# A change to a kernel

A Trainium2 kernel in raw Bass. Each change is traced through the code before it is run; then its result is given, and at the end why.

## The inputs

The reference program's inputs, by name, type and shape:

~~~text
x: float32 [64, 32, 512]
itok_B_0_15: int32 [64]
itok_B_6_15: int32 [64]
itok_Bx16_0_63: int32 [64, 16]
itok_B_207_1644: int32 [64]
L0_cond_weights: float32 [16, 32, 32]
L1_cond_base_weight: float32 [512, 512]
L1_cond_base_bias: float32 [512]
L1_cond_lora_A_w: float32 [32, 16, 512]
L1_cond_lora_B_w: float32 [32, 512, 16]
L2_cond_Wq: float32 [4096, 512]
L2_cond_Wk: float32 [1024, 512]
L2_cond_Wv: float32 [1024, 512]
L2_cond_Wo: float32 [512, 4096]
L2_cond_q_norm_w: float32 [128]
L2_cond_k_norm_w: float32 [128]
L2_cond_k_cache: float32 [64, 32, 8, 128]
L2_cond_v_cache: float32 [64, 32, 8, 128]
L3_cond_weights: float32 [16, 32, 32]
~~~

## The kernel

This version passes the check below. Parts that the changes do not touch are left out, as marked.

~~~python
from contextlib import ExitStack
import concourse.bass as bass
import numpy as np
from concourse import mybir
F32 = mybir.dt.float32
F32R = mybir.dt.float32r
I32 = mybir.dt.int32
ALU = mybir.AluOpType
ACT = mybir.ActivationFunctionType
B, C, T = 64, 32, 512
D, HQ, HK = 128, 32, 8
REP = HQ // HK
PAGES, PSIZE, NPP = 64, 32, 16
L = NPP * PSIZE
RANK, LORAS = 16, 32
CONDS = 16
P = 128
BT = P // C
NT = B // BT
HC = T // P
KW = (NPP + 1) * PSIZE
# ... lines 22 to 24 left out
UG = BT * HK
NU = B * HK
SPLIT_AT = 5
SPLIT_LAG = 4
FIRST_AT = {8: 0, 13: 1}
# ... lines 30 to 36 stand in the diff
NEG = -1e30
TWO_PI = 2.0 * np.pi
C1 = 6.28125
C2 = float(np.float32(1.93500518798828125e-3))
C3 = float(np.float32(TWO_PI - 6.28125 - 1.93500518798828125e-3))
ROUND = 1.5 * 2.0 ** 23
PI_IN = float(np.nextafter(np.float32(np.pi), np.float32(0)))
def ge(eng, sem, val):
    if not isinstance(val, int) or val > 0:
        eng.wait_ge(sem, val)
def build(nc, x, cond_row, id_row, bt_row, idx_pages, seq_tok, seq_all, w0, w3, wb, bias,
          lora_a, lora_b, wqk, wv, wo, qn, kn, kT_cache, v_cache, ident_c, iota_c, row_c, invf_c,
          hmask_c, out):
    ctx = ExitStack()
    with ctx:
        def sb(name, shape, dt=F32):
            return ctx.enter_context(nc.sbuf_tensor(name, shape, dt))
        def rounded(name, region_at, offset, n):
            return nc.alloc_sbuf_tensor_at(name, [P, n], F32R, offset=region_at + 4 * offset)
        def sem(name):
            return ctx.enter_context(nc.semaphore(name))
        qkT_d = nc.dram_tensor("qkT_d", (B, D, QKB, P), F32, kind="Internal").ap()
        v_d = nc.dram_tensor("v_d", (REP, NT * P, VB, D), F32, kind="Internal").ap()
        oT_d = nc.dram_tensor("oT_d", (NT, D, BT, T), F32, kind="Internal").ap()
        x2_d = nc.dram_tensor("x2_d", (NT, P, T), F32, kind="Internal").ap()
        atA = -(-nc.sbuf_base // 32) * 32
        regA = sb("regA", [P, HQ * T])
        x2T_hi, x2T_lo = (rounded(f"x2T_{part}", atA, i * HC * NT * P, HC * NT * P)[:, :].rearrange("p (c n) -> p c n", c=HC)
                          for i, part in enumerate(("hi", "lo")))
        WSZ = H2 * T
        wo_hi, wo_lo = (rounded(f"wo_{part}", atA, i * WSZ, WSZ)[:, :] for i, part in enumerate(("hi", "lo")))
        wo_raw = regA[:, WSZ:2 * WSZ]
        KSZ, VSZ, OSZ = (NPP + 1) * HK * PSIZE, 4 * HK * D, VB * D
        KV = KSZ + VSZ + OSZ
        atK = -(-nc.sbuf_base // 32) * 32
        regK = sb("regK", [P, 2 * KV])
        k_sb = [regK[:, i * KV:i * KV + KSZ].rearrange("p (s h t) -> p s h t", s=NPP + 1, h=HK) for i in range(2)]
# ... lines 74 to 77 left out
        o3_raw = [regK[:, KV + i * H2 * P:KV + (i + 1) * H2 * P] for i in range(2)]
        o3_parts = [rounded(f"o3_{part}", atK, KV + (2 + i) * H2 * P, H2 * P)[:, :] for i, part in enumerate(("hi", "lo"))]
        tabs = regK[:, KV:KV + 4 * NT * D].rearrange("p (k t d) -> p k t d", k=4, t=NT)
        at = [0]
        def inK(n):
            at[0] += n
            assert at[0] <= 2 * KV
            return regK[:, at[0] - n:at[0]]
        x2_sb = [inK(T) for _ in range(4)]
        wb_lo = rounded("wb_lo", atK, at[0], HC * T)[:, :]
        wb_sb = inK(HC * T)
        x_sb = [inK(T) for _ in range(4)]
        x1_sb = [inK(T) for _ in range(4)]
        x1T_sb = [inK(T) for _ in range(4)]
        bd0 = [inK(P) for _ in range(4)]
        a4 = [inK(BT * HC * RANK).rearrange("p (c n) -> p c n", c=HC) for _ in range(4)]
        b4 = [inK(T) for _ in range(4)]
        hT = [inK(P) for _ in range(4)]
# ... lines 96 to 102 stand in the diff
        def inC(n):
            at[0] += n
            assert at[0] <= CSZ
            return regC[:, at[0] - n:at[0]]
        def parts(name, n):
            at[0] += n
            assert at[0] <= CSZ
            return rounded(name, atC, at[0] - n, n)[:, :]
        w_hi = [parts(f"w_hi{i}", HC * T) for i in range(2)]
        w_raw = [regC[:, at[0] + i * HC * T:at[0] + (i + 1) * HC * T] for i in range(2)]
        w_lo = [parts(f"w_lo{i}", HC * T) for i in range(2)]
        t12 = [inC(T) for _ in range(4)]
# ... lines 115 to 118 left out
        qr_sb = [inC(T) for _ in range(4)]
        x1T_hi, x1T_lo = ([rounded(f"x1T_{part}{i}", atC, at[0] - 2 * T + (2 * k + i) * T, T)[:, :] for i in range(2)]
                          for k, part in enumerate(("hi", "lo")))
        st_sb = [inC(T) for _ in range(2)]
        sq_sb = inC(T)
        qn_sb = qr_sb[0].rearrange("p (k d) -> p k d", k=4)[:, 0:2, :]
        hmask = qr_sb[0][0:BT * RANK, 2 * P:3 * P]
        invf, seqi = qr_sb[0][:, 3 * P:3 * P + D // 2], qr_sb[0][:, 3 * P + D // 2:4 * P].bitcast(I32)
# ... lines 127 to 136 stand in the diff
        k_hi.append(parts("k_hi1", KW))
# ... lines 138 to 155 stand in the diff
        seqt = sb("seqt", [P, NT], I32)
        pos = sb("pos", [P, NT])
        seqf = sb("seqf", [P, B])
        HD = D // 2
        ang, turns, red = (regK[:, KV + (i + 4) * NT * HD:KV + (i + 5) * NT * HD] for i in range(3))
# ... lines 161 to 168 stand in the diff
        rstd = sb("rstd", [P, 4, 4])
        epsc = sb("epsc", [P, 1])
        nmx = sb("nmx", [P, 4])
        rs = sb("rs", [P, 4])
        rinv = sb("rinv", [P, 4])
        warm = sb("warm", [P, 2])
        hold = sb("hold", [P, 4])
        S = ctx.enter_context(nc.psum_tensor("S", [P, 1024], F32))
        oP = ctx.enter_context(nc.psum_tensor("oP", [P, 2048], F32))
        bank2 = [ctx.enter_context(nc.psum_tensor(f"bank{i}", [P, 512], F32)) for i in range(6, 8)]
        bank = [S[:, 0:512], S[:, 512:1024]] + [oP[:, i * 512:(i + 1) * 512] for i in range(4)] + [b[:, :] for b in bank2]
        pT, yP = bank[6], bank[7]
        S0 = 512 - 9 * PSIZE
        scores = S[:, S0:S0 + KW]
        o_heads = oP[:, :].rearrange("p (j q r s) -> p j q r s", j=4, q=4, s=C)[:, :, 0, :, :]
# ... lines 184 to 214 left out
        s_mask, s_qk, s_mx, s_exp, s_ri, s_p = (sem(f"s_{x}") for x in ("mask", "qk", "mx", "exp", "ri", "p"))
        s_ta, s_tb, s_evA, s_evB = sem("s_ta"), sem("s_tb"), sem("s_evA"), sem("s_evB")
        s_pv, s_po = sem("s_pv"), sem("s_po")
        s_ohi, s_oev, s_ost, s_ostst = sem("s_ohi"), sem("s_oev"), sem("s_ost"), sem("s_ostst")
        s_wo, s_x2r, s_x2y, s_x2yst = sem("s_wo"), sem("s_x2r"), sem("s_x2y"), sem("s_x2yst")
        s_o3 = [sem(f"s_o3{i}") for i in range(2)]
# ... lines 221 to 232 stand in the diff
            for dst, src in ((cond[:], cond_row), (ids, id_row)):
                sp.dma_start(dst, src).then_inc(s_ids, 16)
            sp.dma_start(w0_sb, w0).then_inc(s_w0, 16)
            def load_x(i, j):
                i, j, t = tile(i, j)
                sp.dma_start(x_sb[j], x[bass.ds(t, 1)].rearrange("a p n -> p (a n)")).then_inc(s_xin[j], 16)
            def load_b(i, j):
                i, j, t = tile(i, j)
                _, rows = nc.values_load_multi_w_load_instructions(
                    ids[0:1, bass.ds(t * BT, BT)], engines=SP, min_val=0, max_val=LORAS - 1)
                for b in range(BT):
                    sp.dma_start(b4[j][b * RANK:(b + 1) * RANK, :],
                                 lora_b[bass.ds(rows[b], 1)].rearrange("a r n -> r (a n)")).then_inc(s_bin[j], 16)
# ... lines 246 to 265 left out
            with sp.Fori(2, NT // 4) as i:
                for j in range(4):
                    sp.wait_ge(s_x1, i * 4 - 3 + j)
                    load_x(i, j)
# ... lines 270 to 276 stand in the diff
                for t in range(NT):
                    sp.wait_ge(s_vc, j * NT + t + 1)
                    sp.dma_start(v_d[:, t * P:(t + 1) * P, j, :].rearrange("r p d -> p r d"),
                                 st_sb[t % 2].rearrange("p (r d) -> p r d", r=REP)).then_inc(s_vst[t % 2], 16)
# ... lines 281 to 289 stand in the diff
            def load_own_k(b, par):
                sp.dma_start(k_sb[par][:, NPP, :, :].rearrange("p h t -> p (h t)"),
                             qkT_d[bass.ds(b, 1), :, HK:QKB, :].rearrange("a p e n -> p (a e n)")).then_inc(s_k[par], 16)
            def load_q(b, par):
                sp.dma_start(q_sb[par][:, :],
                             qkT_d[bass.ds(b, 1), :, 0:HK, :].rearrange("a p e n -> p (a e n)")).then_inc(s_q[par], 16)
            def load_own_v(b, par):
                for r in range(REP):
                    sp.dma_start(vo_sb[par][r * C:(r + 1) * C, :],
                                 v_d[r, bass.ds(b * C, C), :, :].rearrange("p j d -> p (j d)")).then_inc(s_vs[par], 16)
# ... lines 300 to 306 stand in the diff
                             st_sb[t % 2].rearrange("p (b n) -> p b n", b=BT)).then_inc(s_qst[t % 2], 16)
            with sp.Fori(0, (QKB - 2) // 2) as ee:
                for k in range(2):
                    e = ee * 2 + k
                    for t in range(NT):
                        store_qk(e, t)
                        if t == NT - LAG:
                            sp.dma_start(w_raw[k],
                                         wqk[bass.ds(e + 2, 1)].rearrange("a p c n -> p (a c n)")).then_inc(s_w, 16)
            for t in range(NT):
                store_qk(QKB - 2, t)
            for t in range(NT):
                store_qk(QKB - 1, t)
                if t == 2:
                    for j in range(2):
                        sp.wait_ge(s_vst[j], 16 * VB * NT // 2)
                    sp.wait_ge(s_qst[0], 16 * ((QKB - 1) * NT // 2 + 1))
                    load_own_k(0, 0)
# ... lines 325 to 338 stand in the diff
                        sp.wait_ge(s_qp, g * (2 * BT) + 2 * (k + 1))
# ... lines 340 to 346 stand in the diff
                    sp.dma_start(oT_d[bass.ds(g, 1), :, k, :].rearrange("a p n -> p (a n)"), o_st).then_inc(s_ostst, 16)
                    if last and k == 2:
                        sp.wait_ge(s_klo, NU - HK)
# ... lines 350 to 369 stand in the diff
                sp.dma_start(xy[i], x2_d[bass.ds(g, 1)].rearrange("a p n -> p (a n)")).then_inc(s_xy[i], 16)
            def store_out(g, i):
                sp.wait_ge(s_out, g + 1)
                sp.dma_start(out[bass.ds(g, 1)].rearrange("a p n -> p (a n)"), xy[i]).then_inc(s_outst, 16)
# ... lines 374 to 381 stand in the diff
            sp.wait_ge(s_o3lo, 1)
            load_o(2, 0)
# ... lines 384 to 390 left out
            with sp.Fori(0, NT // 2 - 2) as gg:
                for i in range(2):
                    turn_over(gg * 2 + i, i, True)
# ... lines 394 to 399 left out
        def _(pool):
# ... lines 401 to 403 left out
            def pick(i, j):
                ge(pool, s_hmm, i * 4 - 3 + j)
                _, rows = nc.values_load_multi_w_load_instructions(
                    ids[0:1, bass.ds(i * 16 + 4 * j, BT)], engines=PL, min_val=0, max_val=LORAS - 1)
                for b in range(BT):
                    nc.gpsimd.tensor_copy(a4[j][:, :, b * RANK:(b + 1) * RANK],
                                          la_sb[:, bass.ds(rows[b], 1), :].rearrange("p a (c r) -> p (a c) r", c=HC))\
# ... lines 411 to 413 left out
            with pool.Fori(1, NT // 4) as i:
# ... lines 415 to 419 left out
            def next_idx(b, k):
                nc.gpsimd.tensor_copy(idx[k][:], idx_all[:, bass.ds(b * 4, 4)]).then_inc(s_idx, 1)
            def gather_v(k, par, m):
                nc.gpsimd.indirect_dma_start(
                    out=v_sb[par][:, m, :], out_offset=None, in_=v_cache,
                    in_offset=bass.IndirectOffsetOnAxis(ap=idx[k][:, m:m + 1], axis=0)).then_inc(s_v[par], 16)
# ... lines 426 to 432 left out
            def add_halves(e, t):
# ... lines 434 to 436 left out
                for lo, hi in ((0, HD), (HD, 0)):
                    nc.gpsimd.tensor_tensor(qv[:, :, lo:lo + HD], t1_sb[t % 2][:, :, lo:lo + HD],
                                            t2_sb[t % 2][:, :, hi:hi + HD], ALU.add).then_inc(s_qr, 1)
# ... lines 440 to 444 left out
            def step(g, u):
                fixed = isinstance(g, int)
                k, m = (u - 10) // HK, (u - 10) % HK
                if m < 4 and not (fixed and not 2 <= g * BT + k + 2 < B):
                    if m == 0:
                        b = g * BT + (k + 2)
                        pool.wait_ge(s_idx, b + 1)
                        pool.wait_ge(s_po, g * (2 * BT) + 2 * (k + 1))
                        next_idx(b + 1, (k + 3) % 4)
                    gather_v((k + 2) % 4, k % 2, m)
# ... lines 455 to 467 left out
            pool.wait_ge(s_po, NU // 4)
# ... lines 469 to 471 left out
        def _(act):
            def pick(dst, table, tile, done):
                _, cs = nc.values_load_multi_w_load_instructions(
                    cond[0:1, bass.ds(tile * BT, BT)], engines=[mybir.EngineType.Activation], min_val=0, max_val=CONDS - 1)
                for b in range(BT):
                    at = slice(b * C, (b + 1) * C)
                    nc.scalar.copy(dst[at, at], table[at, bass.ds(cs[b], 1), :].rearrange("p a d -> p (a d)")).then_inc(done, 1)
            def x1_turned(i, j):
                i, j, t = tile(i, j)
                act.wait_ge(s_tx1, t + 1)
                nc.scalar.copy(x1T_sb[j], bank[4]).then_inc(s_x1T, 1)
                act.wait_ge(s_x1T, t + 1)
                nc.scalar.copy(x1T_hi[j % 2], x1T_sb[j]).then_inc(s_x1hi, 1)
# ... lines 485 to 487 left out
            def x2_turned(i, j):
# ... lines 489 to 492 left out
                act.dma_start(x2_d[bass.ds(t, 1)].rearrange("a p n -> p (a n)"), x2_sb[j]).then_inc(s_x2st[j], 16)
            def split_w(block, k, c):
                if c == 0:
                    act.wait_ge(s_w, 16 * block + 16)
                at = slice(c * T, (c + 1) * T)
                nc.scalar.copy(w_hi[k][:, at], w_raw[k][:, at]).then_inc(s_whi, 1)
# ... lines 499 to 520 left out
            for c in range(HC):
                nc.scalar.copy(wb_hi[:, c * T:(c + 1) * T], wb_sb[:, c * T:(c + 1) * T]).then_inc(s_wbhi, 1)
# ... lines 523 to 527 left out
            for j in range(VB):
                for t in range(NT):
# ... lines 530 to 532 left out
                    nc.scalar.copy(st_sb[t % 2], bank[t % 4]).then_inc(s_vc, 1)
# ... lines 534 to 539 left out
            def squares(e, t):
# ... lines 541 to 546 left out
                nc.scalar.activation(sd[:, t % 4, :], ss[:, t % 4, :], ACT.Sqrt, bias=epsc[:], scale=1.0 / D).then_inc(s_sd, 1)
            def evac(e, t):
                act.wait_ge(s_tq, e * NT + t + 1)
                ge(act, s_qst[t % 2], e * 128 + 16 * (t // 2))
                nc.scalar.copy(st_sb[t % 2].rearrange("p (b h s) -> p h b s", b=BT, h=4),
# ... lines 552 to 566 left out
            with act.Fori(0, QKB // 2 - 1) as ee:
                block_qk(ee * 2 + 1, 1)
                block_qk(ee * 2 + 2, 0)
            def split_k(n, u, pair):
# ... lines 571 to 573 left out
                ge(act, s_qk, n - 1)
                nc.scalar.copy(k_hi[u % 2].rearrange("p (s t) -> p s t", t=PSIZE), k_sb[b][:, :, h, :]).then_inc(s_khi, 1)
            def split_q(m, u, pair):
                b, h = u // HK % 2, u % HK
                if h == 0:
                    act.wait_ge(s_q[b], pair * 16 + 16)
                ge(act, s_qk, m * 4 - 4)
                nc.scalar.copy(q_hi[u // 4 % 2], q_sb[b][:, h * P:h * P + HW]).then_inc(s_qhi, 1)
            def exps(n, u):
                act.wait_ge(s_mx, n + 1)
# ... lines 584 to 598 stand in the diff
            def own_turned(g, u):
                act.wait_ge(s_tb, g * HK + u // 4)
                ge(act, s_po, g * HK + (u // 4 - 1))
                nc.scalar.copy(pTo_sb, pT[:, 0:P]).then_inc(s_evB, 1)
            def split_wo(half, h, raw):
                if h == 0:
# ... lines 605 to 611 stand in the diff
                    own_turned(g, u)
                if not (fixed and n + 1 >= NU):
                    exps(n + 1, u + 1)
                if not (fixed and n + 4 >= NU):
                    split_k(n + 4, u + 4, g * 2 + (u + 4) // (2 * HK))
                act.wait_ge(s_ta, n + 1)
# ... lines 618 to 626 stand in the diff
                if t in FIRST_AT:
                    if FIRST_AT[t] == 0:
                        split_q(0, 0, 0)
# ... lines 630 to 634 left out
                    split_k(2, 2, 0)
                evac(QKB - 1, t)
# ... lines 637 to 654 stand in the diff
                nc.scalar.copy(o3_hi[i].rearrange("p (r b s) -> p b r s", b=BT, s=C),
                               o3_raw[i].rearrange("p (b r s) -> p b r s", b=BT, s=C)).then_inc(s_o3hi, 1)
                ge(act, s_l3, g - 1)
# ... lines 658 to 663 stand in the diff
                split_wo(1, h, wo3_raw)
            high(1, 1)
            with act.Fori(1, NT // 2) as gg:
                for i in range(2):
                    high(gg * 2 + i, i)
        @block.vector
        def _(dve):
# ... lines 671 to 683 left out
            def own_rank(i, j):
                i, j, t = tile(i, j)
                dve.wait_ge(s_hmm, t + 1)
                nc.vector.tensor_tensor(hT[j][0:BT * RANK, :], bank[5][0:BT * RANK, 0:P], hmask, ALU.mult).then_inc(s_hT, 1)
            def add1(i, j):
                i, j, t = tile(i, j)
                dve.wait_ge(s_mm1, t + 1)
                ge(dve, s_x2st[j], i * 16)
                nc.vector.tensor_tensor(x2_sb[j], bank[2 + j % 2], x1_sb[j], ALU.add).then_inc(s_x2, 1)
            def x2_low(i, j):
                i, j, t = tile(i, j)
                at = bass.ds(t * P, P)
                dve.wait_ge(s_x2T, t + 1)
                nc.vector.tensor_tensor(x2T_lo[:, :, at], bank[6 + j % 2].rearrange("p (c n) -> p c n", c=HC),
                                        x2T_hi[:, :, at].bitcast(F32), ALU.subtract).then_inc(s_x2lo, 1)
            def split_w(block, k, c):
                dve.wait_ge(s_whi, block * HC + (c + 1))
                at = slice(c * T, (c + 1) * T)
# ... lines 702 to 707 left out
            def round1a(i, first, last):
                for j in range(4):
# ... lines 710 to 714 left out
                    if not (first and j == 0):
# ... lines 716 to 723 left out
            for c in range(HC):
                dve.wait_ge(s_wbhi, c + 1)
                at = slice(c * T, (c + 1) * T)
                nc.vector.tensor_tensor(wb_lo[:, at], wb_sb[:, at], wb_hi[:, at].bitcast(F32), ALU.subtract).then_inc(s_wblo, 1)
            dve.wait_ge(s_const, 32)
            round1a(0, True, False)
            with dve.Fori(1, NT // 4 - 1) as i:
# ... lines 731 to 733 left out
            dve.wait_ge(s_late, LATE)
# ... lines 735 to 737 left out
            link(nc.vector.tensor_tensor(a3, pos[:, :].unsqueeze(2).to_broadcast([P, NT, HD]),
                                         invf[:, :].unsqueeze(1).to_broadcast([P, NT, HD]), ALU.mult))
            for k, turn in ((0, 0.0), (1, 0.25)):
                link(nc.vector.tensor_scalar(red, ang, 1.0 / TWO_PI, turn, ALU.mult, ALU.add))
                link(nc.vector.tensor_scalar(turns, red, ROUND, None, ALU.add))
                link(nc.vector.tensor_scalar(turns, turns, ROUND, None, ALU.subtract))
                link(nc.vector.scalar_tensor_tensor(out=red, in0=turns, scalar=-C1, in1=ang, op0=ALU.mult, op1=ALU.add))
                link(nc.vector.scalar_tensor_tensor(out=red, in0=turns, scalar=-C2, in1=red, op0=ALU.mult, op1=ALU.add))
                link(nc.vector.scalar_tensor_tensor(out=red, in0=turns, scalar=-C3, in1=red, op0=ALU.mult, op1=ALU.add))
                link(nc.vector.tensor_scalar(red, red, turn * TWO_PI, PI_IN, ALU.add, ALU.min))
                nc.vector.tensor_scalar(trig[k], red, -PI_IN, None, ALU.max).then_inc(s_ang, 1)
# ... lines 749 to 756 stand in the diff
            dve.wait_ge(s_sin, 2)
            sin3, cos3 = (trig[k].rearrange("p (t f) -> p t f", t=NT) for k in range(2))
            for k in range(2):
                for half, sign in ((0, 1.0), (HD, -1.0)):
                    w = qn_sb[:, k, half:half + HD].unsqueeze(1).to_broadcast([P, NT, HD])
                    nc.vector.tensor_tensor(tabs[:, 2 * k, :, half:half + HD], cos3, w, ALU.mult)
                    last = nc.vector.scalar_tensor_tensor(out=tabs[:, 2 * k + 1, :, half:half + HD], in0=sin3, scalar=sign,
                                                          in1=w, op0=ALU.mult, op1=ALU.mult)
            link(last)
            nc.vector.memset(epsc[:], EPS).then_inc(s_tab, 1)
            def rotate(e, t, k):
# ... lines 768 to 770 left out
                ge(dve, s_qr, n * 2 - 2)
                dve.wait_ge(s_rstd, n + 1)
                for m, dst in ((0, t1_sb), (1, t2_sb)):
                    for h in range(4):
                        last = nc.vector.scalar_tensor_tensor(
                            out=dst[t % 2][:, h, :], in0=bank[t % 4][:, h * D:(h + 1) * D], scalar=rstd[:, t % 4, h:h + 1],
                            in1=tabs[:, 2 * k + m, t, :], op0=ALU.mult, op1=ALU.mult)
                last.then_inc(s_rot, 1)
            def block_qk(e, buf, table):
# ... lines 780 to 792 stand in the diff
                dve.wait_ge(s_khi, n + 1)
                lo, hi = (k[u % 2].rearrange("p (s t) -> p s t", t=PSIZE) for k in (k_lo, k_hi))
                nc.vector.tensor_tensor(lo, k_sb[b][:, :, h, :], hi.bitcast(F32), ALU.subtract).then_inc(s_klo, 1)
            def split_q(m, u):
                b, h, i = u // HK % 2, u % HK, u // 4 % 2
                dve.wait_ge(s_qhi, m + 1)
                nc.vector.tensor_tensor(q_lo[i], q_sb[b][:, h * P:h * P + HW], q_hi[i].bitcast(F32), ALU.subtract)\
                    .then_inc(s_qp, 1)
            def masked_max(n, u, b):
                if u % HK == 0:
                    dve.wait_ge(s_mask, b + 1)
# ... lines 804 to 810 stand in the diff
                nc.vector.reciprocal(rinv[:, u % 4:u % 4 + 1], rs[:, u % 4:u % 4 + 1]).then_inc(s_ri, 1)
            def normalise(n, u):
                dve.wait_ge(s_ri, n + 1)
# ... lines 814 to 833 stand in the diff
                    split_k(n + 3, u + 3)
                if not (fixed and n + 2 >= NU):
                    masked_max(n + 2, u + 2, g * BT + (u + 2) // HK)
# ... lines 837 to 849 stand in the diff
                block_qk(ee * 2 + 1, 1, 0)
# ... lines 851 to 856 left out
            split_k(2, 2)
# ... lines 858 to 877 stand in the diff
                                        o3_raw[i].rearrange("p (b r s) -> p b r s", b=BT, s=C),
                                        o3_hi[i].rearrange("p (r b s) -> p b r s", b=BT, s=C).bitcast(F32), ALU.subtract)\
# ... lines 880 to 889 left out
            for h in range(H2):
# ... lines 891 to 893 left out
            with dve.Fori(0, NT // 2 - 1) as gg:
                for i in range(2):
                    low(gg * 2 + (i + 2), i)
                    residual3(gg * 2 + (i + 1), 1 - i)
                    finish(gg * 2 + i, i)
# ... lines 899 to 902 left out
        def _(pe):
# ... lines 904 to 1010 left out
            def turn_p(g, u):
                n = g * UG + u
                pe.wait_ge(s_p, n + 1)
                if u % 4:
                    ge(pe, s_evA, n)
                else:
                    ge(pe, s_evB, g * HK + u // 4)
                transposes(pT, p_sb[u % 4]).then_inc(s_ta, 1)
            def turn_own(g, u):
                pe.wait_ge(s_evA, g * UG + u + 1)
                nc.tensor.transpose(pT[:, 0:P], po_sb[u // 4 % 2], ident[:]).then_inc(s_tb, 1)
            def values(g, u):
                n = g * UG + u
                b, j = u // HK % 2, u % 4
                if u % HK == 0:
                    pair = g * 2 + u // (2 * HK)
                    pe.wait_ge(s_v[b], pair * 64 + 64)
                    ge(pe, s_ost, g * BT + u // HK)
# ... lines 1029 to 1031 left out
                for m in range(4):
                    last = nc.tensor.matmul(oP[:, j * 512:j * 512 + P], v_sb[b][:, m, u % HK * D:(u % HK + 1) * D],
                                            pT_sb[u % 2][:, m * P:(m + 1) * P], start=(m == 0), stop=False)
                last.then_inc(s_pv, 1)
                if j == 3:
# ... lines 1037 to 1039 left out
                    at = u // 4 % 2 * D
                    for r in range(4):
                        rows = slice(r * C, (r + 1) * C)
                        last = nc.tensor.matmul(oP[:, r * 512:r * 512 + P], vo_sb[b][rows, at:at + D], pTo_sb[rows, :],
                                                start=False, stop=True)
                    last.then_inc(s_po, 1)
            def split_product(dst, o, w, h, first, last):
                rows, cols = slice(h * P, (h + 1) * P), slice(h * T, (h + 1) * T)
# ... lines 1048 to 1070 stand in the diff
                    values(g - 1, UG - 1)
                if u % 4 == 3:
                    turn_own(g, u)
# ... lines 1074 to 1077 left out
            with pe.Fori(0, QKB // 2 - 1) as ee:
                block_qk(ee * 2 + 1, 1, False)
                block_qk(ee * 2 + 2, 0, False)
            block_qk(QKB - 1, 1, True)
# ... lines 1082 to 1097 stand in the diff
                for h in range(H2):
                    if first:
                        pe.wait_ge(s_wolo, H2 + h + 1)
                    last = split_product(bank[i], (o3_hi[i], o3_lo[i]), (wo_hi, wo3_lo), h, h == 0, h == H2 - 1)
# ... lines 1102 to 1109 left out
            with pe.Fori(1, NT // 2) as gg:
                for i in range(2):
                    out_proj3(gg * 2 + i, i, False)
                    mix3(gg * 2 + (i - 1), 1 - i)
            mix3(NT - 1, 1)
def kernel(x, itok_B_0_15, itok_B_6_15, itok_Bx16_0_63, itok_B_207_1644, L0_cond_weights, L1_cond_base_weight,
# ... lines 1116 to 1119 left out
    def blocks(w, n):
        return np.asarray(w).reshape(n, T, HC, P).transpose(0, 3, 2, 1)
    bt = np.asarray(itok_Bx16_0_63)
    seq = np.asarray(itok_B_207_1644)
    of_row = np.arange(P) // C
    lora_a = np.asarray(L1_cond_lora_A_w).reshape(LORAS, RANK, HC, P).transpose(3, 0, 2, 1).reshape(P, LORAS, HC * RANK)
    arrays = {
# ... lines 1127 to 1133 stand in the diff
        "w0": np.tile(np.asarray(L0_cond_weights).transpose(1, 0, 2), (BT, 1, 1)),
        "w3": np.tile(np.asarray(L3_cond_weights).transpose(1, 0, 2), (BT, 1, 1)),
        "wb": np.asarray(L1_cond_base_weight).reshape(T, HC, P).transpose(2, 1, 0),
        "bias": np.asarray(L1_cond_base_bias).reshape(1, T),
        "lora_a": lora_a,
        "lora_b": np.asarray(L1_cond_lora_B_w).transpose(0, 2, 1),
        "wqk": np.concatenate([blocks(L2_cond_Wq, HK), blocks(L2_cond_Wk, HK // 4)]),
        "wv": blocks(L2_cond_Wv, VB),
        "wo": np.asarray(L2_cond_Wo).reshape(T, 2, H2, D).transpose(1, 3, 2, 0).reshape(2, D, H2 * T),
        "qn": np.repeat(np.asarray(L2_cond_q_norm_w).reshape(1, D), P, axis=0),
        "kn": np.repeat(np.asarray(L2_cond_k_norm_w).reshape(1, D), P, axis=0),
        "kT_cache": np.asarray(L2_cond_k_cache).transpose(0, 3, 2, 1).reshape(PAGES, D, HK * PSIZE),
        "v_cache": np.asarray(L2_cond_v_cache).reshape(PAGES * PSIZE, HK * D),
        "ident_c": np.eye(P, dtype=np.float32),
        "iota_c": np.tile(np.arange(L, dtype=np.float32), (P, 1)),
        "row_c": (np.arange(P) % C).astype(np.float32).reshape(P, 1),
        "invf_c": np.tile((1.0 / 10000.0 ** (np.arange(0, D, 2) / D)).astype(np.float32), (P, 1)),
        "hmask_c": np.repeat(np.repeat(np.eye(BT, dtype=np.float32), RANK, axis=0), C, axis=1),
    }
    arrays = {k: np.ascontiguousarray(v) for k, v in arrays.items()}
# ... lines 1154 to 1158 left out
    return np.asarray(r.results[0]["out"]).reshape(B, C, T)
~~~

## The check

Each version is built for the chip and then run in the instruction-level simulator with its race detector on. The run must end, and the outputs must be finite and agree with the reference within bounds. A version can fail by a data race, a semaphore race, a deadlock, NaN or inf, wrong values, a read of memory that it has not written, or a refusal by the build. The simulator fills memory that was never written with NaN and refuses most reads of bytes that still belong to an earlier tile. The race detector takes semaphore waits and drains, with what follows from them, as order. Queue order serves between TensorE's matmuls and transposes, except in the row-tile case below; on another engine it does not order a compute instruction's write after an earlier compute instruction's read, whatever the distance. It also counts as data races, when nothing orders them, two engines on one PSUM bank and 32-partition quadrant, reads included; two matmuls from different row tiles of one tiling mode into one bank and quadrant; and two Pool instructions in which different Q7 cores both read or both write the same 16 partitions, the cores being counted from each operand's start partition. A wait on an engine's compute instruction covers its earlier compute instructions. Most reads of SBUF or PSUM bytes last written under another tensor's name are refused, padding included.

## Change 1, to the kernel above

~~~diff
--- before.py
+++ after.py
@@ -30,7 +30,13 @@
 LAG = 3
 ROT = 24
 H2 = HQ // 2
-WO_AT = {UG - 2: 0, UG - 1: 2, 0: 4, 1: 6, 2: 8, 3: 11, 4: 14, 5: H2}
+SLOTS = 6
+WO_AT = {u: 3 if u in (1, 5, 9, 13) else 2 for u in (UG - 2, UG - 1, *range(20))}
+WO_FROM, at = {}, 0
+for u in WO_AT:
+    WO_FROM[u], at = at, at + WO_AT[u]
+assert at == 3 * H2
+WO_END = 21
 WO_SPLIT = 8
 SCALE = 1.0 / float(np.sqrt(D))
 EPS = 1e-6
@@ -96,7 +102,7 @@
         w0_sb = inK(CONDS * C).rearrange("p (k d) -> p k d", k=CONDS)
         la_sb = inK(LORAS * HC * RANK).rearrange("p (k n) -> p k n", k=LORAS)
         ids = inK(B)[0:1, :].bitcast(I32)
-        CSZ = 30 * T + 224
+        CSZ = 17120
         atC = -(-nc.sbuf_base // 32) * 32
         regC = sb("regC", [P, CSZ])
         at[0] = 0
@@ -127,10 +133,14 @@
         idxi = qr_sb[1][:, 0:B * 4].bitcast(I32)
         at[0] = 0
         q_sb = [inC(HK * P) for _ in range(2)]
-        oT_hi = parts("oT_hi", H2 * P)
+        w3_sb = q_sb[0][:, 0:CONDS * C].rearrange("p (k d) -> p k d", k=CONDS)
+        o_st = inC(T)
+        x2r = inC(T)
+        pT_sb = [inC(L) for _ in range(2)]
         q_hi, q_lo = [parts("q_hi0", HW)], [parts("q_lo0", HW)]
         k_hi = [parts("k_hi0", KW)]
         po_sb = [inC(P) for _ in range(2)]
+        pTo_sb = inC(P)
         assert at[0] <= 12 * T
         at[0] = 12 * T
         k_lo = [None, parts("k_lo1", KW)]
@@ -138,18 +148,14 @@
         q_hi.append(parts("q_hi1", HW))
         q_lo.append(parts("q_lo1", HW))
         p_next = [inC(KW) for _ in range(3)]
-        pT_sb = [inC(L) for _ in range(2)]
-        pTo_sb = inC(P)
-        o_st = inC(T)
-        x2r = inC(T)
-        oT_lo = parts("oT_lo", H2 * P)
-        assert at[0] <= CSZ - 2 * KW
-        at[0] = CSZ - 2 * KW
+        oT_hi, oT_lo = (parts(f"oT_{part}", SLOTS * H2 * C) for part in ("hi", "lo"))
+        assert at[0] >= 27 * T
         p_sb = [inC(KW)] + p_next
         k_lo[0] = parts("k_lo0", KW)
-        o3_hi, o3_lo = ((y, x) for x, y in zip((oT_hi, oT_lo), o3_parts))
+        assert at[0] == CSZ
+        o3_hi, o3_lo = ((y, x[:, 0:H2 * P]) for x, y in zip((oT_hi, oT_lo), o3_parts))
         xy = [o_st, x2r]
-        mask = [sb(f"mask{i}", [P, KW]) for i in range(2)]
+        mask = sb("mask", [P, KW])
         ident = sb("ident", [P, P])
         iota = sb("iota", [P, L])
         rowc = sb("rowc", [P, 1])
@@ -161,8 +167,8 @@
         idx_all = sb("idx_all", [P, (B + 1) * 4], I32)
         idx = [sb(f"idx{i}", [P, 4], I32) for i in range(4)]
         cond = sb("cond", [1, B], I32)
-        btab = sb("btab", [1, B * NPP], I32)
-        w3_sb = sb("w3_sb", [P, CONDS, C])
+        btab = sb("btab", [1, 2, BT * NPP], I32)
+        btab0 = sb("btab0", [1, 2 * NPP], I32)
         bd3 = [pT_sb[i][:, 0:P] for i in range(2)]
         ss = sb("ss", [P, 4, 4])
         sd = sb("sd", [P, 4, 4])
@@ -221,12 +227,16 @@
         s_xy = [sem(f"s_xy{i}") for i in range(2)]
         s_o3hi, s_o3lo, s_wo3, s_x3 = sem("s_o3hi"), sem("s_o3lo"), sem("s_wo3"), sem("s_x3")
         s_bd3 = [sem(f"s_bd3{i}") for i in range(2)]
+        s_bt, s_w3 = sem("s_bt"), sem("s_w3")
         s_l3, s_out, s_outst = sem("s_l3"), sem("s_out"), sem("s_outst")
-        LATE = 16 * 10
+        LATE = 16 * 9
         KLOAD = 16 * (NPP + 1)
         block = ctx.enter_context(nc.Block())
         def tile(i, j):
             return i + j // 4, j % 4, i * 4 + j
+        def slot_of(o, par, b):
+            k = 4 + b if par and b < 2 else b
+            return o.rearrange("p (j r n) -> p j r n", j=4, n=SLOTS * C)[:, :, :, k * C:(k + 1) * C]
         @block.sync
         def _(sp):
             SP = [mybir.EngineType.SP]
@@ -270,7 +280,7 @@
                     sp.wait_ge(s_mm1, i * 4 - 3 + j)
                     load_b(i, j)
             for dst, src in ((seqt[:], seq_tok), (invf, invf_c), (rowc[:], row_c), (qn_sb[:, 0, :], qn), (qn_sb[:, 1, :], kn),
-                             (btab[:], bt_row), (iota[:], iota_c), (seqi, seq_all), (idxi, idx_pages), (w3_sb[:], w3)):
+                             (btab0[:], bt_row[:, 0:2 * NPP]), (iota[:], iota_c), (seqi, seq_all), (idxi, idx_pages)):
                 sp.dma_start(dst, src).then_inc(s_late, 16)
             sp.wait_ge(s_late, LATE)
             for j in range(VB):
@@ -281,9 +291,11 @@
                 sp.wait_ge(s_vp, (j + 1) * NT)
                 sp.wait_ge(s_w, 16 * (2 + j))
                 sp.dma_start(w_raw[j], wqk[j].rearrange("p c n -> p (c n)")).then_inc(s_w, 16)
-            def load_pages(b, par, first=0, count=NPP):
-                _, pages = nc.values_load_multi_w_load_instructions(
-                    btab[0:1, bass.ds(b * NPP + first, count)], engines=SP, min_val=0, max_val=PAGES - 1)
+            def load_table(g, par, count):
+                sp.dma_start(btab[0:1, par, 0:count],
+                             bt_row[0:1, bass.ds(g * (BT * NPP) + 2 * NPP, count)]).then_inc(s_bt, 16)
+            def load_pages(table, par, first=0, count=NPP):
+                _, pages = nc.values_load_multi_w_load_instructions(table, engines=SP, min_val=0, max_val=PAGES - 1)
                 for n in range(count):
                     sp.dma_start(k_sb[par][:, first + n, :, :].rearrange("p h t -> p (h t)"),
                                  kT_cache[bass.ds(pages[n], 1)].rearrange("a p n -> p (a n)")).then_inc(s_k[par], 16)
@@ -300,7 +312,7 @@
             sp.wait_ge(s_x2T, NT)
             for j in range(4):
                 sp.wait_ge(s_x2st[j], 16 * (NT // 4))
-            load_pages(0, 0)
+            load_pages(btab0[0:1, 0:NPP], 0)
             def store_qk(e, t):
                 sp.wait_ge(s_qT, e * NT + t + 1)
                 sp.dma_start(qkT_d[t * BT:(t + 1) * BT, :, bass.ds(e, 1), :].rearrange("b p a n -> p b (a n)"),
@@ -325,14 +337,27 @@
                     load_q(0, 0)
                     load_own_v(0, 0)
                 if 4 <= t < 12:
-                    load_pages(1, 1, (t - 4) * 2, 2)
+                    load_pages(btab0[0:1, NPP + (t - 4) * 2:NPP + (t - 3) * 2], 1, (t - 4) * 2, 2)
             load_own_k(1, 1)
             load_q(1, 1)
             load_own_v(1, 1)
             for j in range(2):
                 sp.wait_ge(s_qst[j], 16 * QKB * NT // 2)
             sp.dma_start(wo_raw, wo[0]).then_inc(s_wo_in, 16)
-            def group(g, first, last):
+            def rows_of(g, par):
+                for i in range(2):
+                    a = (1 - i if par else i) * 2 * C
+                    yield x2r[i * 2 * C:(i + 1) * 2 * C, :], x2_d[bass.ds(g, 1), a:a + 2 * C].rearrange("a p n -> p (a n)")
+            def load_rows(g, par):
+                for here, there in rows_of(g, par):
+                    sp.dma_start(here, there).then_inc(s_x2r, 16)
+            def store_rows(g, par):
+                for here, there in rows_of(g, par):
+                    sp.dma_start(there, here).then_inc(s_x2yst, 16)
+            def group(g, par, first, last):
+                if not last:
+                    load_table(g + 1, 1 - par, BT * NPP)
+                sp.wait_ge(s_bt, g * 16 + 16)
                 for k in range(BT):
                     b = g * BT + (k + 2)
                     if not (last and k >= 2):
@@ -340,7 +365,7 @@
                         load_q(b, k % 2)
                         sp.wait_ge(s_klo, g * UG + HK * (k + 1))
                         load_own_k(b, k % 2)
-                        load_pages(b, k % 2)
+                        load_pages(btab[0:1, par, k * NPP:(k + 1) * NPP], k % 2)
                         sp.wait_ge(s_po, g * (2 * BT) + 2 * (k + 1))
                         load_own_v(b, k % 2)
                     sp.wait_ge(s_ost, g * BT + (k + 1))
@@ -350,20 +375,23 @@
                         sp.wait_ge(s_qp, (NU - HK) // 4)
                         sp.wait_ge(s_po, NU // 4 - 2)
                         sp.dma_start(wo3_raw, wo[1]).then_inc(s_wo_in, 16)
-                    if k == 0 and not first:
+                    if k == 2 and not first:
                         sp.wait_ge(s_x2y, g)
-                        sp.dma_start(x2_d[bass.ds(g - 1, 1)].rearrange("a p n -> p (a n)"), x2r).then_inc(s_x2yst, 16)
-                    if k == 1:
-                        ge(sp, s_x2yst, g * 16)
-                        sp.dma_start(x2r, x2_d[bass.ds(g, 1)].rearrange("a p n -> p (a n)")).then_inc(s_x2r, 16)
-            group(0, True, False)
-            with sp.Fori(1, NT - 1) as g:
-                group(g, False, False)
-            group(NT - 1, False, True)
+                        store_rows(g - 1, 1 - par)
+                    if k == 3:
+                        ge(sp, s_x2yst, g * 32)
+                        load_rows(g, par)
+            load_table(0, 0, BT * NPP)
+            group(0, 0, True, False)
+            with sp.Fori(0, NT // 2 - 1) as gg:
+                group(gg * 2 + 1, 1, False, False)
+                group(gg * 2 + 2, 0, False, False)
+            group(NT - 1, 1, False, True)
             sp.wait_ge(s_klo, NU)
             sp.wait_ge(s_qp, NU // 4)
             sp.wait_ge(s_po, NU // 4)
             sp.wait_ge(s_ostst, 16 * 3 * BT)
+            sp.dma_start(w3_sb, w3).then_inc(s_w3, 16)
             def load_o(g, i):
                 sp.dma_start(o3_raw[i], oT_d[bass.ds(g, 1)].rearrange("a p b n -> p (a b n)")).then_inc(s_o3[i], 16)
             def load_xy(g, i):
@@ -374,8 +402,8 @@
             for i in range(2):
                 load_o(i, i)
             sp.wait_ge(s_x2y, NT)
-            sp.dma_start(x2_d[NT - 1], x2r).then_inc(s_x2yst, 16)
-            sp.wait_ge(s_x2yst, 16 * NT)
+            store_rows(NT - 1, 1)
+            sp.wait_ge(s_x2yst, 32 * NT)
             for i in range(2):
                 load_xy(i, i)
             sp.wait_ge(s_ostst, 16 * B)
@@ -584,15 +612,14 @@
                 p = p_sb[u % 4]
                 nc.scalar.activation(p, p, ACT.Exp, bias=nmx[:, u % 4:u % 4 + 1],
                                      scale=-1.0, accum_out=rs[:, u % 4:u % 4 + 1]).then_inc(s_exp, 1)
-            def out_heads(g, u):
+            def out_heads(g, u, par):
                 q = (u - 4) // 4
                 act.wait_ge(s_po, g * HK + (q + 1))
                 if q % 2 == 0:
-                    if q == 0:
+                    b = q // 2
+                    if b == 2:
                         ge(act, s_wo, g)
-                    b = q // 2
-                    nc.scalar.copy(oT_hi.rearrange("p (j r n) -> p j r n", j=4, n=P)[:, :, :, b * C:(b + 1) * C],
-                                   o_heads).then_inc(s_ohi, 1)
+                    nc.scalar.copy(slot_of(oT_hi, par, b), o_heads).then_inc(s_ohi, 1)
                 else:
                     ge(act, s_ostst, g * (16 * BT) + 16 * (q // 2))
                     nc.scalar.copy(o_st.rearrange("p (j r s) -> p j r s", j=4, s=C), o_heads).then_inc(s_ost, 1)
@@ -605,7 +632,7 @@
                     act.wait_ge(s_wo_in, 16 * half + 16)
                 at = slice(h * T, (h + 1) * T)
                 nc.scalar.copy(wo_hi[:, at], raw[:, at]).then_inc(s_wohi, 1)
-            def step(g, u):
+            def step(g, u, par):
                 n = g * UG + u
                 fixed = isinstance(n, int)
                 if u % 4 == 0 and not (fixed and n == 0):
@@ -618,9 +645,9 @@
                 ge(act, s_pv, n - 1)
                 nc.scalar.copy(pT_sb[u % 2], pT).then_inc(s_evA, 1)
                 if u % 4 == 0 and not (fixed and n == 0):
-                    out_heads(g, u)
-                if u % 4 == 3 and not (fixed and n + 5 >= NU):
-                    split_q(g * (UG // 4) + (u // 4 + 2), u + 5, g * 2 + (u + 5) // (2 * HK))
+                    out_heads(g, u, par)
+                if u % 4 == 2 and not (fixed and n + 6 >= NU):
+                    split_q(g * (UG // 4) + (u // 4 + 2), u + 6, g * 2 + (u + 6) // (2 * HK))
             for t in range(NT):
                 if t + LAG < NT:
                     squares(QKB - 1, t + LAG)
@@ -637,18 +664,22 @@
             split_k(3, 3, 0)
             split_q(1, 4, 0)
             for u in range(ROT):
-                step(0, u)
+                step(0, u, 0)
                 if 0 <= u - WO_SPLIT < H2:
                     split_wo(0, u - WO_SPLIT, wo_raw)
-            with act.Fori(0, NT - 1) as g:
+            def group(g, par):
                 for u in range(ROT, UG):
-                    step(g, u)
+                    step(g, u, par)
                 for u in range(ROT):
-                    step(g + 1, u)
+                    step(g + 1, u, 1 - par)
+            with act.Fori(0, NT // 2 - 1) as gg:
+                group(gg * 2, 0)
+                group(gg * 2 + 1, 1)
+            group(NT - 2, 0)
             for u in range(ROT, UG):
-                step(NT - 1, u)
+                step(NT - 1, u, 1)
             own_turned(NT - 1, UG)
-            out_heads(NT - 1, UG)
+            out_heads(NT - 1, UG, 1)
             def high(g, i):
                 act.wait_ge(s_o3[i], (g - i) * 8 + 16)
                 ge(act, s_wo3, g - 1)
@@ -658,6 +689,7 @@
                 pick(bd3[i], w3_sb, g, s_bd3[i])
             act.wait_ge(s_late, LATE)
             act.wait_ge(s_zero3, 2)
+            act.wait_ge(s_w3, 16)
             high(0, 0)
             act.wait_ge(s_wo, NT)
             for h in range(H2):
@@ -749,8 +781,7 @@
                 dve.wait_ge(s_ang, k + 1)
             for c in range(HC):
                 split_w(VB, 0, c)
-            for i in range(2):
-                nc.vector.memset(mask[i][:, L:KW], 0.0)
+            nc.vector.memset(mask[:, L:KW], 0.0)
             nc.vector.tensor_copy(seqf[:], seqi)
             nc.vector.memset(idx_all[:, B * 4:], 0.0)
             nc.vector.tensor_scalar(idx_all[:, 0:B * 4], idxi, float(PSIZE), rowc[:], ALU.mult, ALU.add).then_inc(s_idx0, 1)
@@ -780,13 +811,13 @@
                 for t in range(NT):
                     rotate(e, t, table)
                     if buf is None and t == NT - 4:
-                        make_mask(0, 0)
+                        make_mask(0)
                         split_q(0, 0)
                         split_k(0, 0)
                     if 0 <= t - SPLIT_AT - SPLIT_LAG < HC and buf is not None:
                         split_w(e + (VB + 1), 1 - buf, t - SPLIT_AT - SPLIT_LAG)
-            def make_mask(b, par):
-                nc.vector.tensor_scalar(mask[par][:, 0:L], iota[:], seqf[:, bass.ds(b, 1)], NEG, ALU.is_ge, ALU.mult)\
+            def make_mask(b):
+                nc.vector.tensor_scalar(mask[:, 0:L], iota[:], seqf[:, bass.ds(b, 1)], NEG, ALU.is_ge, ALU.mult)\
                     .then_inc(s_mask, 1)
             def split_k(n, u):
                 b, h = u // HK % 2, u % HK
@@ -804,7 +835,7 @@
                 dve.wait_ge(s_qk, n + 1)
                 nc.vector.memset(hold[:, u % 4:u % 4 + 1], 0.0)
                 nc.vector.tensor_tensor_reduce(
-                    out=p_sb[u % 4], in0=scores, in1=mask[u // HK % 2][:], scale=-SCALE, scalar=3e38,
+                    out=p_sb[u % 4], in0=scores, in1=mask[:], scale=-SCALE, scalar=3e38,
                     op0=ALU.add, op1=ALU.min, accum_out=nmx[:, u % 4:u % 4 + 1]).then_inc(s_mx, 1)
             def inverse(n, u):
                 dve.wait_ge(s_exp, n + 1)
@@ -814,20 +845,19 @@
                 p, j = p_sb[u % 4], u % 4
                 nc.vector.tensor_scalar(po_sb[u // 4 % 2][:, j * C:(j + 1) * C], p[:, L:KW], rinv[:, j:j + 1], None, ALU.mult)
                 nc.vector.tensor_scalar(p[:, 0:L], p[:, 0:L], rinv[:, j:j + 1], None, ALU.mult).then_inc(s_p, 1)
-            def out_low(g, b):
+            def out_low(g, b, par):
                 dve.wait_ge(s_ohi, g * BT + (b + 1))
-                at = slice(b * C, (b + 1) * C)
-                lo, hi = (o.rearrange("p (j r n) -> p j r n", j=4, n=P)[:, :, :, at] for o in (oT_lo, oT_hi))
+                lo, hi = (slot_of(o, par, b) for o in (oT_lo, oT_hi))
                 nc.vector.tensor_tensor(lo, o_heads, hi.bitcast(F32), ALU.subtract).then_inc(s_oev, 1)
             def residual(g):
                 dve.wait_ge(s_wo, g + 1)
-                dve.wait_ge(s_x2r, g * 16 + 16)
+                dve.wait_ge(s_x2r, g * 32 + 32)
                 nc.vector.tensor_tensor(x2r, yP, x2r, ALU.add).then_inc(s_x2y, 1)
             def split_wo(half, h, lo, raw):
                 dve.wait_ge(s_wohi, half * H2 + h + 1)
                 at = slice(h * T, (h + 1) * T)
                 nc.vector.tensor_tensor(lo[:, at], raw[:, at], wo_hi[:, at].bitcast(F32), ALU.subtract).then_inc(s_wolo, 1)
-            def step(g, u, before):
+            def step(g, u, before, par):
                 n = g * UG + u
                 fixed = isinstance(n, int)
                 if not (fixed and n + 3 >= NU):
@@ -837,13 +867,13 @@
                 if not (fixed and n + 1 >= NU):
                     inverse(n + 1, u + 1)
                     normalise(n + 1, u + 1)
-                if u % HK == 3 and not (fixed and n + HK >= NU):
-                    make_mask(g * BT + (u // HK + 1), (u // HK + 1) % 2)
-                if u % 4 == 1 and not (fixed and n + 3 >= NU):
-                    split_q(g * (UG // 4) + (u // 4 + 1), u + 3)
+                if u % HK == 5 and not (fixed and n + 3 >= NU):
+                    make_mask(g * BT + (u // HK + 1))
+                if u % 4 == 3 and not (fixed and n + 5 >= NU):
+                    split_q(g * (UG // 4) + (u // 4 + 2), u + 5)
                 if u % HK == 4:
-                    out_low(g, u // HK)
-                if before is not None and u == 6:
+                    out_low(g, u // HK, par)
+                if before is not None and u == WO_END:
                     residual(before)
             block_qk(0, 0, 0)
             with dve.Fori(0, HK // 2 - 1) as ee:
@@ -858,20 +888,25 @@
             masked_max(1, 1, 0)
             inverse(0, 0)
             normalise(0, 0)
+            split_q(1, 4)
             for u in range(ROT):
                 if u == 4:
                     for j in range(2):
                         dve.wait_ge(s_qst[j], 16 * QKB * NT // 2)
-                step(0, u, None)
+                step(0, u, None, 0)
                 if 0 <= u - WO_SPLIT < H2:
                     split_wo(0, u - WO_SPLIT, wo_lo, wo_raw)
-            with dve.Fori(0, NT - 1) as g:
+            def group(g, par):
                 for u in range(ROT, UG):
-                    step(g, u, None)
+                    step(g, u, None, par)
                 for u in range(ROT):
-                    step(g + 1, u, g)
+                    step(g + 1, u, g, 1 - par)
+            with dve.Fori(0, NT // 2 - 1) as gg:
+                group(gg * 2, 0)
+                group(gg * 2 + 1, 1)
+            group(NT - 2, 0)
             for u in range(ROT, UG):
-                step(NT - 1, u, None)
+                step(NT - 1, u, None, 1)
             def low(g, i):
                 dve.wait_ge(s_o3hi, g + 1)
                 nc.vector.tensor_tensor(o3_lo[i].rearrange("p (r b s) -> p b r s", b=BT, s=C),
@@ -1048,23 +1083,26 @@
                 for m, (a, c) in enumerate(((0, 0), (0, 1), (1, 0))):
                     done = nc.tensor.matmul(dst, o[a][:, rows], w[c][:, cols], start=(first and m == 0), stop=(last and m == 2))
                 return done
-            def out_proj(g, h0, h1):
-                if h0 == 0:
+            def out_proj(g, par, first, count):
+                if first == 0:
                     pe.wait_ge(s_oev, g * BT + BT)
                     pe.wait_ge(s_wolo, H2)
-                for h in range(h0, h1):
-                    last = split_product(yP, (oT_hi, oT_lo), (wo_hi, wo_lo), h, h == 0, h == H2 - 1)
-                if h1 == H2:
+                for i in range(first, first + count):
+                    h, (a, w) = i // 3, ((oT_hi, wo_hi), (oT_hi, wo_lo), (oT_lo, wo_hi))[i % 3]
+                    at = (h * SLOTS + (2 if par else 0)) * C
+                    last = nc.tensor.matmul(yP, a[:, at:at + P], w[:, h * T:(h + 1) * T],
+                                            start=(i == 0), stop=(i == 3 * H2 - 1))
+                if first + count == 3 * H2:
                     last.then_inc(s_wo, 1)
-            def step(g, u, before):
+            def step(g, u, before, par):
                 n = g * UG + u
                 fixed = isinstance(n, int)
                 if not (fixed and n + 2 >= NU):
                     score(n + 2, u + 2, g * (UG // 4) + (u + 2) // 4)
                 turn_p(g, u)
                 of = g if u >= UG - 2 else before
-                if u in WO_AT and WO_AT[u] < H2 and of is not None:
-                    out_proj(of, WO_AT[u], WO_AT[(u + 1) % UG])
+                if u in WO_AT and of is not None:
+                    out_proj(of, par if of is g else 1 - par, WO_FROM[u], WO_AT[u])
                 if u > 0:
                     values(g, u - 1)
                 elif not (fixed and n == 0):
@@ -1082,16 +1120,20 @@
             score(1, 1, 0)
             pe.wait_ge(s_qT, QKB * NT)
             for u in range(ROT):
-                step(0, u, None)
-            with pe.Fori(0, NT - 1) as g:
+                step(0, u, None, 0)
+            def group(g, par):
                 for u in range(ROT, UG):
-                    step(g, u, None)
+                    step(g, u, None, par)
                 for u in range(ROT):
-                    step(g + 1, u, g)
+                    step(g + 1, u, g, 1 - par)
+            with pe.Fori(0, NT // 2 - 1) as gg:
+                group(gg * 2, 0)
+                group(gg * 2 + 1, 1)
+            group(NT - 2, 0)
             for u in range(ROT, UG):
-                step(NT - 1, u, None)
+                step(NT - 1, u, None, 1)
             values(NT - 1, UG - 1)
-            out_proj(NT - 1, WO_AT[0], H2)
+            out_proj(NT - 1, 1, WO_FROM[0], 3 * H2 - WO_FROM[0])
             def out_proj3(g, i, first):
                 pe.wait_ge(s_o3lo, g + 1)
                 ge(pe, s_x3, g - 1)
@@ -1127,7 +1169,7 @@
         "x": np.asarray(x).reshape(NT, P, T),
         "cond_row": np.asarray(itok_B_0_15).reshape(1, B),
         "id_row": np.asarray(itok_B_6_15).reshape(1, B),
-        "bt_row": bt.reshape(1, B * NPP),
+        "bt_row": np.concatenate([bt.reshape(1, B * NPP), bt.reshape(1, B * NPP)[:, 0:2 * NPP]], axis=1),
         "idx_pages": np.repeat(bt.reshape(B, 4, 4).transpose(2, 0, 1).reshape(4, B * 4), PSIZE, axis=0),
         "seq_tok": seq.reshape(NT, BT)[:, of_row].T,
         "seq_all": np.repeat(seq.reshape(1, B), P, axis=0),
~~~

### Trace

1. The diff, hunk by hunk.
- Constants: SLOTS=6, and WO_AT/WO_FROM spread 48 matmuls over 22 units; WO_END=21.
- regC: CSZ=17120; o_st, x2r, pT_sb and pTo_sb move below 12T; oT_hi and oT_lo become 3072 columns each, above; w3_sb aliases q_sb[0]; there is one mask.
- btab becomes two 64-entry halves plus btab0; new s_bt and s_w3; LATE is 16*9; bt_row grows by 32 entries.
- SP: load_table, split row loads and stores (32 counts per tile), group with par, w3 load at the end.
- ACT: out_heads writes slots and waits s_wo only at b==2; split_q is one unit earlier.
- DVE: single mask made at u%8==5, split_q at u%4==3, residual at u==21.
- PE: out_proj by single matmuls with a slot offset; the loops run in pairs.

2. Sizes. HW is needed: split_q takes columns h*P to h*P+HW with h 0 or 4, for four heads, so HW=512. Lower part: q_sb 2048, o_st 2560, x2r 3072, pT_sb 4096, q_hi0/q_lo0 5120, k_hi0 5664, po_sb 5920, pTo_sb 6048, which is under 6144. Upper part from 6144: k_lo1 6688, k_hi1 7232, q_hi1/q_lo1 8256, p_next 9888, oT_hi 12960, oT_lo 16032, p_sb[0] 16576, k_lo0 17120. Both asserts hold, and CSZ matches. Outside, regC grows by 1536 words while mask gives 544, w3_sb 512 and btab 864, so total space shrinks.

3. Table. load_table(15) reads from 15*64+32=992 to 1056, exactly the extended row. `sp.wait_ge(s_bt, g * 16 + 16)` with g+1's load possibly in flight: can load g+1 supply the 16 for load g? For g=0, table 0 and table 1 are both issued before the wait for 16 on the one s_bt. The Trainium skill says a DMA raises its semaphore in single steps from up to 16 engines, and that two in flight on one semaphore can fill each other's count. The copy of a [1, 64] row may have its increments mixed this way, so this is a suspicion of a semaphore race. How the simulator counts a DMA's 16 is not printed. The passing code also has such counts, e.g. s_k with 17 loads, but it waits there for the full total; the stores on s_ostst are separately gated. Here the wait is for a partial total. This stays open.

4. Mask. In step u=5, masked_max(7) reads mask, inverse(6) increments s_ri, and normalise waits s_ri, which covers the earlier read. make_mask then writes. The next reader waits s_mask at u%8==0. Closed by `dve.wait_ge(s_ri, n + 1)`.

5. Slots. Odd tiles put b0,b1 in slots 4,5 and b2,b3 in 2,3; the matmul reads from slot 2, giving order b2,b3,b0,b1. rows_of swaps the 64-row halves with a=(1-i)*64, which agrees. Even tiles read slots 0 to 3. Overwrite of slots 2,3 waits `ge(act, s_wo, g)` at u=20; out_proj's last matmuls come at u=19. PE does not need ACT's u=20 for those, so no cycle.

6. Matmul counts: 22 units, four with 3 and eighteen with 2, gives 48=3*H2. The tail uses WO_FROM[0]=4 and 44 matmuls. It agrees.

7. x2r: residual(g-1) at u=21, store at k==2, reload at k==3 after s_x2yst reaches 32g. Ordered, and no wait on something later appears.

8. Which bytes does oT_hi now cover in the earlier phase? Early layout: w_hi 0 to 8T, w_lo 8T to 16T, t12 16T to 20T, qr_sb 20T to 24T, st_sb 24T to 26T, sq_sb 26T to 27T. Lines 115 to 118 are unseen, but the 27T assert, and the DVE wait on s_qst that guarded the old oT_lo (12064 to 14112), agree with st_sb at 12288 to 13312. New oT_hi is 9888 to 12960, so it covers st_sb[0] and part of st_sb[1]. The old oT_hi stood at 2048.

9. First write: ACT step(0, 4, 0), out_heads q=0, b=0. slot_of writes 32 columns in each of 16 blocks of 192; block 13 begins at 9888+2496=12384, inside st_sb[0], and block 15 at 12768.

10. Last readers of st_sb: store_qk(9, 14) from st_sb[0] and store_qk(9, 15) from st_sb[1]. ACT's evac(9, 14) waits s_qst[0] for 9*128+112, which covers stores up to t=12 only; evac(9, 15) covers t=13. After evac(9, 15) ACT runs split_k(3), split_q(1) and step(0, 0..4), with no s_qst wait printed.

11. Does another chain carry the final s_qst to ACT? DVE waits for it at `if u == 4:` before its step(0, 4). ACT's needs before its write include: s_mx 6 for exps(5), produced by masked_max(5) in DVE step 3; s_ta 5, needing s_p 5, from normalise(4) in DVE step 3; s_qk 7 for split_k(8), meaning score(6), whose k_lo comes from DVE step 3; s_po 1 from values(0, 3), needing po_sb parts up to unit 3. All are before the DVE wait.

12. SP's path: it waits both s_qst totals only after load_own_v(1, 1), and the first thing after is wo_raw. ACT sees s_wo_in only at u=8. The k, q and own-v loads for b=0 and 1 are issued before that wait. load_own_k(0, 0) waits only for s_qst[0] of t=0. A later DMA finishing on the queue says nothing of an earlier one: the Trainium skill says completion is not FIFO per issuing engine. Omitted waits inside split_k cannot be shown to help, and a wait inside the t loop at t=13 comes before these stores.

13. So ACT's copy into oT_hi at 12384 and the DMA read of st_sb[0] for t=14 have nothing between them. The guard stayed on DVE, where oT_lo is written, while ACT's tensor was moved over the same bytes.

14. w3_sb: its load follows s_klo and s_qp waits, and pick waits s_w3 before reading. The q_hi copies end before s_qp. Closed.

15. Weighing: the st_sb conflict is missing an order on every schedule, and it arises around unit 4 of the first tile. The s_bt partial count is a second candidate whose treatment by the detector is uncertain. Values and space trace correctly. The forecast is a data race between the store of st_sb and ACT's write of oT_hi.

Verdict before the run: it fails with a data race (chance of passing: 9 in 100).

### Result

The version failed with a semaphore race.

~~~text
SemaphoreRace: SP (I-1785) waits for semaphore $214 s_bt >= 16, which can be met by SP (I-1782) (incremented it to 16) and also by SP (I-1783) (incremented it to 32): on hardware the wait may pass after either.
~~~

## Trying a fix

Step 3 found it: tables 0 and 1, I-1782 and I-1783, both raise s_bt before I-1785 waits for 16. Each wait must precede the next load, placed after k == 1's s_klo wait, which follows the old table's reads. Step 13's missing s_qst order on ACT is restored too.

~~~diff
--- before.py
+++ after.py
@@ -356,6 +356,4 @@
                     sp.dma_start(there, here).then_inc(s_x2yst, 16)
             def group(g, par, first, last):
-                if not last:
-                    load_table(g + 1, 1 - par, BT * NPP)
                 sp.wait_ge(s_bt, g * 16 + 16)
                 for k in range(BT):
@@ -379,4 +377,6 @@
                         sp.wait_ge(s_x2y, g)
                         store_rows(g - 1, 1 - par)
+                    if k == 2 and not last:
+                        load_table(g + 1, 1 - par, BT * NPP)
                     if k == 3:
                         ge(sp, s_x2yst, g * 32)
@@ -665,4 +665,7 @@
             split_q(1, 4, 0)
             for u in range(ROT):
+                if u == 4:
+                    for j in range(2):
+                        act.wait_ge(s_qst[j], 16 * QKB * NT // 2)
                 step(0, u, 0)
                 if 0 <= u - WO_SPLIT < H2:
~~~

Only table g can raise s_bt to g * 16 + 16, since load g + 1 is issued after that wait; 16 loads still match 16 waits. ACT now waits for 1280 on each s_qst before oT_hi covers st_sb, as DVE already does, and SP's stores need nothing from ACT's step 4. No space changes. An alias or wait in left-out lines remains the main risk, but the printed slots, counts and row halves agree. Chance of passing: 77 in 100.

The patched version passed the check.

The run confirms the `s_bt` cure, not a chip's behaviour, on which it was not run. "Each wait must precede the next load" goes too far: a semaphore per half would serve. The prefetch now starts later. "Missing s_qst order" guesses at left-out lines. The diff of change 1 took no such wait from ACT, so "restored" is false; the wait may be needless.

## Why change 1 failed

The increment that the wait does not count must be ordered after the wait, or after the increment that it counts. The Trainium skill's DMA page gives the reason: up to 16 engines finish apart. Before the change, all of `btab` was loaded once under `s_late`, and SP waited for the full `LATE`. On a chip, `load_pages` could take page numbers from a half not yet landed and fetch wrong K pages (not run).

The trace in hindsight. Step 3 found the pair and the skill's rule, then wrote "This stays open". It held back because "How the simulator counts a DMA's 16 is not printed". The check lists a semaphore race among its failures, and two unordered increments of 16 before a wait for 16 are one. Nothing more about counting was needed.

Step 15 then put it second, behind an `st_sb` race said to lack an order "on every schedule". Steps 8 to 13 rested that on printed lines only, although several waits on ACT and PE before `out_heads` are left out. Step 12 set those inside `split_k` aside with "cannot be shown to help". Its "says nothing of an earlier one" is also too broad: within one ring a later packet's write comes after an earlier packet's read. `load_own_k(1, 1)` is issued after the last stores have been issued, so a wait on `s_k[1]` for unit 8, if left-out lines 571 to 573 hold it, may already put ACT's write after the reads of `st_sb`. Step 13's "nothing between them" therefore does not follow. The run before the fix reported only `s_bt`, and the patched version adds the ACT wait, so neither run shows an `st_sb` race. The certainty was not earned.

To carry over. When a prefetch DMA is issued ahead of the wait for the previous one, add up everything issued on that semaphore by then: a wait below that total, with both DMAs in flight, is a semaphore race. Use a separate semaphore, wait for the full total, or issue the prefetch after the wait.
